# A change to a kernel

A Trainium2 kernel in raw Bass. Each change is traced through the code before it is run; then its result is given, and at the end why.

## The inputs

The reference program's inputs, by name, type and shape:

~~~text
x: float32 [128, 32, 128]
cond_1024: float32 [128, 128]
L0_cond_Wm: float32 [128, 768]
L0_cond_bm: float32 [768]
L0_cond_Lam_re: float32 [32]
L0_cond_Lam_im: float32 [32]
L0_cond_B_re: float32 [32, 128]
L0_cond_B_im: float32 [32, 128]
L0_cond_C_re: float32 [128, 32]
L0_cond_C_im: float32 [128, 32]
L0_cond_D_diag: float32 [128]
L0_cond_log_step: float32 [32]
L0_cond_Wc: float32 [128, 256]
L0_cond_bc: float32 [256]
L0_cond_W1: float32 [128, 512]
L0_cond_b1: float32 [512]
L0_cond_W2: float32 [512, 128]
L0_cond_b2: float32 [128]
~~~

## The kernel

This version passes the check below. Parts that the changes do not touch are left out, as marked.

~~~python
from contextlib import ExitStack
import numpy as np
import concourse.bass as bass
from concourse import mybir
ALU = mybir.AluOpType
ACT = mybir.ActivationFunctionType
F32 = mybir.dt.float32
F32R = mybir.dt.float32r
I32 = mybir.dt.int32
STEPS = 4
PAIRS = STEPS // 2
LAST_PARTS = slice(0, STEPS // 2), slice(STEPS // 2, STEPS)
RING = 3
# ... lines 14 to 25 left out
def conditioned_s5_block(nc, x, cond, Wm, bm, Lam_re, Lam_im, B_re, B_im, C_re, C_im, D_diag,
                         log_step, Wc, bc, W1, b1, W2, b2, out):
    NB, L, D = x.shape
    P = Lam_re.shape[0]
    FF = W1.shape[1]
    NC = L // STEPS
    NF = FF // D
    CW = STEPS * D
    HB = NB // 2
    R = 2 * P
    assert NB == D == 128 and P == 32 and CW == PSUM_COLUMNS and NF * D == FF
    with ExitStack() as ctx:
        def sb(name, shape, dt=F32):
            return ctx.enter_context(nc.sbuf_tensor(name, shape, dt))
        def bank(name):
            return ctx.enter_context(nc.psum_tensor(name, [128, PSUM_COLUMNS], F32))
        def sem(name):
            return ctx.enter_context(nc.semaphore(name))
# ... lines 44 to 47 left out
        d_row = sb("d_row", [1, D])
        ones_row = sb("ones_row", [1, 128])
        ident = sb("ident", [128, 128])
        same_part = sb("same_part", [128, R])
        other_part = sb("other_part", [128, R])
        b1_rows = sb("b1_rows", [NF, D])
        b1_col = sb("b1_col", [D, NF])
        w1_sb = sb("w1_sb", [D, FF])
        w1_hi = sb("w1_hi", [D, FF], F32R)
        w1_lo = sb("w1_lo", [D, FF], F32R)
# ... lines 58 to 61 left out
        ones_r = sb("ones_r", [128, 128], F32R)
        scale1T = sb("scale1T", [D, NB])
# ... lines 64 to 72 stand in the diff
        gate_ff = sb("gate_ff", [NB, D])
        lam_rows = sb("lam_rows", [1, 3, 4, P])
        lam = sb("lam", [128, 3])
        series_even = sb("series_even", [128, 4])
        series_odd = sb("series_odd", [128, 4])
        sign = sb("sign", [128, 1])
# ... lines 79 to 84 stand in the diff
        sines = sb("sines", [128, 2])
        b_parts = sb("b_parts", [R, D])
        b_swapped = sb("b_swapped", [R, D])
# ... lines 88 to 95 stand in the diff
        x_sb = sb("x_sb", [NB, NC, CW])
        n1 = sb("n1", [NB, 4, CW])
        x_shifted = sb("x_shifted", [NB, RING, CW])
        skip_part = sb("skip_part", [NB, RING, CW])
        skip = sb("skip", [NB, RING, CW])
        uT = sb("uT", [D, RING, STEPS, NB])
        z = sb("z", [2 * R, NC, PAIRS, NB])
        y1 = sb("y1", [NB, NC, CW])
# ... lines 104 to 117 left out
        p_t1, p_t2, p_b, p_c = bank("p_t1"), bank("p_t2"), bank("p_b"), bank("p_c")
        p_h = [bank("p_h0"), bank("p_h1")]
        p_y = [bank("p_y0"), bank("p_y1")]
        x_landed = [sem(f"x_landed{c}") for c in range(NC)]
        log_step_landed, lam_landed, b_landed, c_landed = (sem("log_step_landed"), sem("lam_landed"), sem("b_landed"),
                                                           sem("c_landed"))
        cond_landed, wmod_a_landed, wmod_landed = sem("cond_landed"), sem("wmod_a_landed"), sem("wmod_landed")
        wc_landed, bm_landed, bc_landed, d_landed = sem("wc_landed"), sem("bm_landed"), sem("bc_landed"), sem("d_landed")
# ... lines 126 to 138 stand in the diff
        modT_in_psum, mod_a_in_psum = sem("modT_in_psum"), sem("mod_a_in_psum")
        mod_b_in_psum, mod_c_in_psum = sem("mod_b_in_psum"), sem("mod_c_in_psum")
        modT_ready, skip_tables_ready = sem("modT_ready"), sem("skip_tables_ready")
        modulation2_ready, ff_tables_ready = sem("modulation2_ready"), sem("ff_tables_ready")
        w1_hi_ready, w1_split = sem("w1_hi_ready"), sem("w1_split")
        b2_hi_ready, b2_split_ready = sem("b2_hi_ready"), sem("b2_split_ready")
        raw_ready, stats_ready = [sem("raw1_ready"), sem("raw2_ready")], [sem("stats1_ready"), sem("stats2_ready")]
        var_eps_ready = [sem("var_eps1_ready"), sem("var_eps2_ready")]
        power_ready = [sem("power1_ready"), sem("power2_ready")]
        rstd_ready = [sem("rstd1_ready"), sem("rstd2_ready")]
        n1_ready, n2_ready = sem("n1_ready"), sem("n2_ready")
        n_in_psum, uT_ready = sem("n_in_psum"), sem("uT_ready")
        b_done, z_ready, c_done = sem("b_done"), sem("z_ready"), sem("c_done")
        x_shifted_ready, skip_part_ready, skip_ready = (sem("x_shifted_ready"), sem("skip_part_ready"),
                                                        sem("skip_ready"))
        gated_ready, y1_ready = sem("gated_ready"), sem("y1_ready")
        w_part_ready, w_ready, w_in_psum = sem("w_part_ready"), sem("w_ready"), sem("w_in_psum")
        v_hi_ready, v_lo_ready = sem("v_hi_ready"), sem("v_lo_ready")
        w1_done, h_ready, w2_done = sem("w1_done"), sem("h_ready"), sem("w2_done")
        gated_ff_ready, y2_ready, stored = sem("gated_ff_ready"), sem("y2_ready"), sem("stored")
        even, odd = slice(0, R), slice(R, 2 * R)
# ... lines 160 to 165 left out
        def _(sp):
            def load_x(c):
                sp.dma_start(x_sb[:, c, :], x[:, c * STEPS:(c + 1) * STEPS, :].rearrange("b s d -> b (s d)")) \
                  .then_inc(x_landed[c], 16)
            def load_lam(source, k, landed):
# ... lines 171 to 179 stand in the diff
                sp.dma_start(table[P:R, :], lower).then_inc(b_landed, 16)
            load_x(1)
            sp.dma_start(wmod[:, 6 * D:8 * D], Wc).then_inc(wc_landed, 16)
            sp.dma_start(c_parts[:, 0::2, :], C_re.rearrange("d (o p) -> d o p", o=1).broadcast_to([D, 2, P])) \
# ... lines 184 to 187 left out
            sp.dma_start(w1_sb[:, :], W1).then_inc(w1_landed, 16)
# ... lines 189 to 202 left out
        def _(pool):
            count = {"const": 0}
            def const_link(ins):
                count["const"] += 1
                ins.then_inc(const_chain, 1)
                pool.wait_ge(const_chain, count["const"])
            def mark(table, offsets):
                for at in offsets:
                    ins = pool.affine_select(out=table[:, :], in_=table[:, :], compare_op=ALU.not_equal, fill=1.0,
                                             base=-at, pattern=[[-1, table.shape[1]]], channel_multiplier=1)
                    if at != offsets[-1]:
                        const_link(ins)
                return ins
            def rstd_of(k, c):
# ... lines 217 to 223 left out
                pool.wait_ge(power_ready[k], c + 1)
                pool.tensor_tensor(norm_bias[k][:, c, :], neg_mean[k][:, c, :], rstd[k][:, c, :], ALU.mult) \
# ... lines 226 to 282 stand in the diff
            for i in range(NC):
                if i + 3 < NC:
                    shift_x(i + 3)
# ... lines 286 to 292 left out
        def _(dve):
            count = {"chain": 0}
            def note(ins):
                count["chain"] += 1
                return ins.then_inc(chain, 1)
            def link(ins):
                note(ins)
                dve.wait_ge(chain, count["chain"])
            cells = iter(range(128))
            def cell(width=1):
                at = [next(cells) for _ in range(width)]
                return small[:, at[0]:at[-1] + 1]
            def raw_stats_of(k, c, js=range(STEPS)):
# ... lines 306 to 313 left out
                if js[-1] == STEPS - 1:
                    ins.then_inc(raw_ready[k], 1)
            def mean_var_of(k, c):
# ... lines 317 to 319 left out
                ins.then_inc(stats_ready[k], 1)
            dve.memset(ones_row[:, :], 1.0).then_inc(ones_ready, 1)
# ... lines 322 to 325 left out
            dve.memset(minus_sign[:, :], -1.0)
            link(dve.memset(c_sign[:, :], -2.0))
            for at in (0, 2 * P):
# ... lines 329 to 335 stand in the diff
            clamped, shifted, whole, f1, f, power = (cell() for _ in range(6))
            f2, f4, s4, s2, s1, f_power = cell(), cell(), cell(4), cell(2), cell(), cell()
# ... lines 338 to 383 left out
            link(dve.tensor_tensor(f2, f, f, ALU.mult))
            note(dve.tensor_tensor(f4, f2, f2, ALU.mult))
            note(dve.scalar_tensor_tensor(s2, s4[:, 1::2], f2, s4[:, 0::2], ALU.mult, ALU.add))
# ... lines 387 to 465 stand in the diff
                dve.tensor_copy(b2_split[0:1, :], b2_hi[0:1, :].bitcast(F32)).then_inc(b2_split_ready, 1)
                dve.tensor_tensor(b2_split[32:33, :], b2_rows[32:33, :], b2_hi[32:33, :].bitcast(F32), ALU.subtract) \
                   .then_inc(b2_split_ready, 1)
            def scale_input(c):
                dve.wait_ge(n_in_psum, c + 1)
                if c == 0:
                    dve.wait_ge(modT_ready, 1)
                if c >= RING:
                    dve.wait_ge(b_done, PAIRS * (c - RING) + 1)
                dve.tensor_tensor(uT[:, c % RING, :, :], steps(p_t1[:, :]), over_steps(scale1T), ALU.mult) \
                   .then_inc(uT_ready, 1)
            def state(c, k):
# ... lines 478 to 494 stand in the diff
                if c >= RING:
                    dve.wait_ge(w_ready, c - RING + 1)
                dve.tensor_tensor(steps(w_part[:, s, :]), steps(n2[:, s, :]), over_steps(scale2), ALU.mult) \
                   .then_inc(w_part_ready, 1)
            def shift_w(c):
                s = c % RING
                if c >= RING:
                    dve.wait_ge(w_in_psum, c - RING + 1)
                dve.wait_ge(w_part_ready, c + 1)
# ... lines 504 to 510 stand in the diff
                    ins = dve.scalar_tensor_tensor(w_part[:, 0, at], y1[:, 0, at], mean_var[1][:, 0, j, 0:1],
                                                   scale2[:, :], ALU.subtract, ALU.mult)
                ins.then_inc(w_part_ready, 1)
            def shift_first_w():
                dve.wait_ge(w_part_ready, 1)
                dve.wait_ge(power_ready[1], 1)
                for j in range(STEPS):
                    at = slice(j * D, (j + 1) * D)
                    ins = dve.scalar_tensor_tensor(w[:, 0, at], w_part[:, 0, at], rstd[1][:, 0, j:j + 1],
                                                   shift2[:, :], ALU.mult, ALU.add)
                ins.then_inc(w_ready, 1)
            def low_v(c):
                s = c % RING
                if c >= RING:
                    dve.wait_ge(w1_done, NF * (c - RING + 1))
                dve.wait_ge(v_hi_ready, c + 1)
                dve.tensor_tensor(v_lo[:, s, :], p_t2[:, :], v_hi[:, s, :].bitcast(F32), ALU.subtract) \
                   .then_inc(v_lo_ready, 1)
# ... lines 529 to 535 left out
            def add_last_ff():
                c = NC - 1
                for k, part in enumerate(LAST_PARTS):
# ... lines 539 to 546 left out
                    dve.tensor_tensor(y2[:, c, at], ff_bank[:, at], y1[:, c, at], ALU.add).then_inc(y2_ready, 1)
            def raw1(c):
                raw_stats_of(0, c)
            def mean1(c):
                mean_var_of(0, c)
            def raw2(c):
                raw_stats_of(1, c)
# ... lines 554 to 587 stand in the diff
                    state(i + 2, 1)
                if i + 1 < NC:
# ... lines 590 to 607 left out
        def _(act):
# ... lines 609 to 630 left out
            def high_v(c):
                act.wait_ge(w_in_psum, c + 1)
                if c >= RING:
                    act.wait_ge(w1_done, NF * (c - RING + 1))
                nc.scalar.copy(v_hi[:, c % RING, :], p_t2[:, :]).then_inc(v_hi_ready, 1)
            def gelu(f, c):
                if f == 0 and c >= 2:
                    act.wait_ge(w2_done, c - 1)
                act.wait_ge(w1_done, NF * c + f + 1)
                nc.scalar.activation(h[:, c % 2, f, :], p_h[f % 2][:, :], ACT.Gelu_apprx_tanh,
                                     bias=b1_col[:, f:f + 1]).then_inc(h_ready, 1)
            act.wait_ge(ones_ready, 1)
            nc.scalar.activation(first_sine[:, :], ones_row[:, 0:1], ACT.Sin)
            act.wait_ge(condT_in_psum, 1)
            nc.scalar.copy(condT[:, :], p_b[:, 0:NB]).then_inc(condT_ready, 1)
# ... lines 646 to 655 stand in the diff
                nc.scalar.activation(cT_pair[rows, k * D:(k + 1) * D], p_y[0][rows, 0:D], ACT.Identity,
# ... lines 657 to 676 stand in the diff
                    norm2(i + 1)
                gelu(1, i)
# ... lines 679 to 685 left out
        def _(pe):
            def turn(dst, src, k):
                return pe.transpose(dst, src, ident[0:k, 0:k])
            def warm(free_bank, times):
                for _ in range(times):
                    pe.matmul(free_bank[:, 0:D], ident[:, :], ident[:, :], start=True, stop=True)
            def modulation(dst, first, width, bias_landed):
                pe.matmul(dst, condT[:, :], wmod[:, first:first + width], start=True, stop=False)
                pe.wait_ge(bias_landed, 16)
                return pe.matmul(dst, ones_row[:, :], mod_bias[:, first:first + width], start=False, stop=True)
            def modulation_by_feature(dst, first):
                pe.matmul(dst, wmod[:, first:first + D], condT[:, :], start=True, stop=False)
                pe.wait_ge(bm_landed, 16)
                return pe.matmul(dst, mod_bias[:, first:first + D], ones_row[:, :], start=False, stop=True)
            def turn_n(c):
                if c >= 1:
                    pe.wait_ge(uT_ready, c)
                for j in range(STEPS):
                    pe.wait_ge(n1_ready, STEPS * c + j + 1)
                    last = turn(p_t1[:, j * D:(j + 1) * D], n1[:, c % 4, j * D:(j + 1) * D], NB)
                last.then_inc(n_in_psum, 1)
            def turn_w(c):
                pe.wait_ge(w_ready, c + 1)
                if c >= 1:
                    pe.wait_ge(v_lo_ready, c)
                for j in range(STEPS):
                    last = turn(p_t2[:, j * D:(j + 1) * D], w[:, c % RING, j * D:(j + 1) * D], NB)
# ... lines 713 to 772 stand in the diff
                          b2_split[:, :].unsqueeze(1).to_broadcast([128, width, D]), start=True, stop=False)
            def feed_forward(f, c):
                last_chunk = c == NC - 1
                if f == 0:
                    if c == 0:
                        pe.wait_ge(w2_landed, 16)
# ... lines 779 to 785 stand in the diff
                    if last_chunk:
                        pe.wait_ge(y2_ready, NC - 1)
                        ff_bias(p_y[1 - c % 2], LAST_PARTS[1])
                pe.wait_ge(h_ready, NF * c + f + 1)
                ends = [part.stop - 1 for part in LAST_PARTS] if last_chunk else [STEPS - 1]
                for j in range(STEPS):
                    ff_bank = p_y[1 - c % 2] if last_chunk and j >= LAST_PARTS[1].start else p_y[c % 2]
                    ins = pe.matmul(ff_bank[:, j * D:(j + 1) * D], h[:, c % 2, f, j * NB:(j + 1) * NB],
                                    w2_sb[:, f, :], start=False, stop=(f == NF - 1 and j in ends))
                    if f == NF - 1 and j in ends:
                        ins.then_inc(w2_done, 1)
# ... lines 797 to 799 left out
            turn(p_b[:, 0:NB], cond_sb[:, :], NB).then_inc(condT_in_psum, 1)
            pe.wait_ge(ones_ready, 1)
# ... lines 802 to 860 stand in the diff
                hidden(2, i)
                feed_forward(1, i)
                if i + 2 < NC:
                    state_outputs(i + 2)
                hidden(3, i)
# ... lines 866 to 874 stand in the diff
_OUTS = [((128, 32, 128), 'float32')]
def kernel(**inputs):
# ... lines 877 to 892 left out
~~~

## The check

Each version is built for the chip and then run in the instruction-level simulator with its race detector on. The run must end, and the outputs must be finite and agree with the reference within bounds. A version can fail by a data race, a semaphore race, a deadlock, NaN or inf, wrong values, a read of memory that it has not written, or a refusal by the build. The simulator fills memory that was never written with NaN and refuses most reads of bytes that still belong to an earlier tile.

## Change 1, to the kernel above

~~~diff
--- before.py
+++ after.py
@@ -64,9 +64,17 @@
         shift1T = sb("shift1T", [D, NB])
         gate_a = sb("gate_a", [NB, D])
         gate_d = sb("gate_d", [NB, D])
+        d_rows = sb("d_rows", [NB, D])
+        d_col = sb("d_col", [D, 1])
+        d_diag = sb("d_diag", [D, D])
+        scale1 = sb("scale1", [NB, D])
+        shift1 = sb("shift1", [NB, D])
         skip_scale = sb("skip_scale", [NB, D])
         skip_shift = sb("skip_shift", [NB, D])
         scale_ff = sb("scale_ff", [NB, D])
+        scale_c = sb("scale_c", [NB, D])
+        shift_c = sb("shift_c", [NB, D])
+        shift_ff = sb("shift_ff", [NB, D])
         scale2 = sb("scale2", [NB, D])
         shift2a = sb("shift2a", [NB, D])
         shift2 = sb("shift2", [NB, D])
@@ -79,6 +87,8 @@
         minus_sign = sb("minus_sign", [128, 1])
         c_sign = sb("c_sign", [128, 1])
         small = sb("small", [128, 128])
+        lam_bar = sb("lam_bar", [128, 2, 2])
+        re_sq, im_sq, re_im = (sb(name, [128, 1]) for name in ("re_sq", "im_sq", "re_im"))
         first_sine = sb("first_sine", [1, 1])
         first_gelu = sb("first_gelu", [1, 1])
         angles = sb("angles", [128, 2])
@@ -88,8 +98,10 @@
         b_bar_part = sb("b_bar_part", [R, 2, D])
         b_bar = sb("b_bar", [R, 2, D])
         bT = sb("bT", [D, 2 * R])
+        bT_odd = sb("bT_odd", [D, 2, R])
         shift_state = sb("shift_state", [2 * R, NB])
         carry_part = sb("carry_part", [128, 2, R])
+        carry_part2 = sb("carry_part2", [128, 2, R])
         carry = sb("carry", [128, 2, R])
         c_parts = sb("c_parts", [D, 4, P])
         cT_pair = sb("cT_pair", [2 * R, 2 * D])
@@ -126,13 +138,17 @@
         w1_landed, w2_landed, b1_landed, b2_landed = (sem("w1_landed"), sem("w2_landed"), sem("b1_landed"),
                                                       sem("b2_landed"))
         const_chain, ident_ready, const_ready = sem("const_chain"), sem("ident_ready"), sem("const_ready")
-        ones_ready, ones_r_ready = sem("ones_ready"), sem("ones_r_ready")
+        ones_ready, ones_r_ready, signs_ready = sem("ones_ready"), sem("ones_r_ready"), sem("signs_ready")
         chain = sem("chain")
         lam_in_psum = sem("lam_in_psum")
         angles_ready, sines_ready = sem("angles_ready"), sem("sines_ready")
         b_bar_ready, bT_in_psum, bT_ready = sem("b_bar_ready"), sem("bT_in_psum"), sem("bT_ready")
         shift_state_in_psum, shift_state_ready = sem("shift_state_in_psum"), sem("shift_state_ready")
-        carry_ready = sem("carry_ready")
+        lam_bar_ready, carry_chain, carry_ready = sem("lam_bar_ready"), sem("carry_chain"), sem("carry_ready")
+        carry_zeroed, d_col_landed, d_diag_ready = sem("carry_zeroed"), sem("d_col_landed"), sem("d_diag_ready")
+        gate_a_in_psum, gate_a_ready, skip_parts_ready = (sem("gate_a_in_psum"), sem("gate_a_ready"),
+                                                          sem("skip_parts_ready"))
+        table_chain = sem("table_chain")
         cT_zeroed, cT_in_psum, cT_ready, b1_col_ready = (sem("cT_zeroed"), sem("cT_in_psum"), sem("cT_ready"),
                                                          sem("b1_col_ready"))
         condT_in_psum, condT_ready = sem("condT_in_psum"), sem("condT_ready")
@@ -171,9 +187,9 @@
                 sp.dma_start(lam_rows[:, k, :, :], source.rearrange("(o g p) -> o g p", o=1, g=1)
                              .broadcast_to([1, 4, P])).then_inc(landed, 16)
             load_lam(log_step, 2, log_step_landed)
-            load_x(0)
             load_lam(Lam_im, 1, lam_landed)
             load_lam(Lam_re, 0, lam_landed)
+            load_x(0)
             sp.dma_start(wmod[:, 2 * D:6 * D], Wm[:, 2 * D:6 * D]).then_inc(wmod_landed, 16)
             for table, upper, lower in ((b_swapped, B_im, B_re), (b_parts, B_re, B_im)):
                 sp.dma_start(table[0:P, :], upper).then_inc(b_landed, 16)
@@ -226,57 +242,92 @@
                     .then_inc(rstd_ready[k], 1)
             def shift_x(c):
                 s = c % RING
-                if c == 0:
-                    pool.wait_ge(skip_tables_ready, 1)
+                if c == 1:
+                    pool.wait_ge(skip_tables_ready, 2)
                 pool.wait_ge(x_landed[c], 16)
-                if c >= RING:
-                    pool.wait_ge(skip_ready, c - RING + 1)
+                if c > RING:
+                    pool.wait_ge(skip_ready, c - RING)
                 pool.tensor_tensor(steps(x_shifted[:, s, :]), steps(x_sb[:, c, :]), over_steps(skip_shift), ALU.add) \
                     .then_inc(x_shifted_ready, 1)
             def scale_skip(c):
                 s = c % RING
-                if c == 0:
-                    pool.wait_ge(skip_tables_ready, 2)
                 pool.wait_ge(n1_ready, STEPS * (c + 1))
-                if c >= RING:
-                    pool.wait_ge(skip_ready, c - RING + 1)
+                if c > RING:
+                    pool.wait_ge(skip_ready, c - RING)
                 pool.tensor_tensor(steps(skip_part[:, s, :]), steps(n1[:, c % 4, :]), over_steps(skip_scale), ALU.mult) \
                     .then_inc(skip_part_ready, 1)
             def add_skip(c):
                 s = c % RING
-                if c >= RING:
+                if c > RING:
                     pool.wait_ge(y1_ready, c - RING + 1)
-                pool.wait_ge(x_shifted_ready, c + 1)
-                pool.wait_ge(skip_part_ready, c + 1)
+                pool.wait_ge(x_shifted_ready, c)
+                pool.wait_ge(skip_part_ready, c)
                 pool.tensor_tensor(skip[:, s, :], skip_part[:, s, :], x_shifted[:, s, :], ALU.add) \
                     .then_inc(skip_ready, 1)
+            def carry_matrices():
+                def link(ins, count):
+                    ins.then_inc(carry_chain, 1)
+                    pool.wait_ge(carry_chain, count)
+                by_row = [R, 2, R]
+                re, im = lam_bar[odd, 0, 0:1], lam_bar[odd, 1, 0:1]
+                pool.wait_ge(lam_bar_ready, 2)
+                pool.tensor_tensor(re_sq[odd, :], re, re, ALU.mult)
+                pool.tensor_tensor(im_sq[odd, :], im, im, ALU.mult)
+                link(pool.tensor_tensor(re_im[odd, :], re, im, ALU.mult), 1)
+                pool.tensor_tensor(lam_bar[odd, 0, 1:2], re_sq[odd, :], im_sq[odd, :], ALU.subtract)
+                link(pool.tensor_tensor(lam_bar[odd, 1, 1:2], re_im[odd, :], re_im[odd, :], ALU.add), 2)
+                pool.tensor_tensor(carry_part[odd, :, :], same_part[odd, :].unsqueeze(1).to_broadcast(by_row),
+                                   lam_bar[odd, 0, :].unsqueeze(2).to_broadcast(by_row), ALU.mult)
+                link(pool.tensor_tensor(carry_part2[odd, :, :], other_part[odd, :].unsqueeze(1).to_broadcast(by_row),
+                                        lam_bar[odd, 1, :].unsqueeze(2).to_broadcast(by_row), ALU.mult), 3)
+                pool.tensor_tensor(carry[odd, :, :], carry_part[odd, :, :], carry_part2[odd, :, :], ALU.add) \
+                    .then_inc(carry_ready, 1)
+            def second_modulation():
+                pool.wait_ge(ff_tables_ready, 1)
+                pool.tensor_tensor(scale2[:, :], scale_c[:, :], scale_ff[:, :], ALU.mult).then_inc(modulation2_ready, 1)
+                pool.tensor_tensor(shift2a[:, :], shift_c[:, :], scale_ff[:, :], ALU.mult).then_inc(table_chain, 1)
+                pool.wait_ge(table_chain, 1)
+                pool.tensor_tensor(shift2[:, :], shift_ff[:, :], shift2a[:, :], ALU.add).then_inc(modulation2_ready, 1)
+            def skip_tables():
+                pool.wait_ge(skip_parts_ready, 1)
+                pool.tensor_tensor(gate_d[:, :], gate_a[:, :], d_rows[:, :], ALU.mult).then_inc(table_chain, 1)
+                pool.wait_ge(table_chain, 2)
+                pool.tensor_tensor(skip_shift[:, :], shift1[:, :], gate_d[:, :], ALU.mult).then_inc(skip_tables_ready, 1)
+                pool.tensor_tensor(skip_scale[:, :], scale1[:, :], gate_d[:, :], ALU.mult).then_inc(skip_tables_ready, 1)
             const_link(pool.memset(ident[:, :], 0.0))
             mark(ident, [0]).then_inc(ident_ready, 1)
             pool.dma_start(d_row[:, :], D_diag.rearrange("(o n) -> o n", o=1)).then_inc(d_landed, 16)
             pool.dma_start(mod_bias[:, 6 * D:8 * D], bc.rearrange("(o n) -> o n", o=1)).then_inc(bc_landed, 16)
+            pool.dma_start(d_col[:, :], D_diag.rearrange("(n o) -> n o", o=1)).then_inc(d_col_landed, 16)
             pool.memset(minus_half[:, :], -0.5)
+            pool.memset(bT_odd[:, 0, :], 0.0)
+            pool.memset(carry[even, :, :], 0.0).then_inc(carry_zeroed, 1)
             pool.memset(same_part[:, :], 0.0)
             const_link(pool.memset(other_part[:, :], 0.0))
-            mark(same_part, [R]).then_inc(const_ready, 1)
-            mark(other_part, [P, 3 * P]).then_inc(const_ready, 1)
+            mark(same_part, [R])
+            const_link(mark(other_part, [P, 3 * P]))
+            pool.wait_ge(signs_ready, 1)
+            pool.tensor_tensor(other_part[:, :], other_part[:, :], minus_sign[:, :].to_broadcast([128, R]), ALU.mult)
             pool.dma_start(b1_rows[:, :], b1.rearrange("(f d) -> f d", f=NF)).then_inc(b1_landed, 16)
+            pool.memset(cT_pair[:, :], 0.0).then_inc(cT_zeroed, 1)
             rstd_of(0, 0)
             for row in (0, 32):
                 pool.dma_start(b2_rows[row:row + 1, :], b2.rearrange("(o n) -> o n", o=1)).then_inc(b2_landed, 16)
-            pool.memset(cT_pair[:, :], 0.0).then_inc(cT_zeroed, 1)
-            shift_x(0)
-            scale_skip(0)
-            add_skip(0)
-            rstd_of(0, 1)
             pool.memset(ones_r[:, :].bitcast(F32), 1.0)
             pool.memset(b2_split[:, :].bitcast(F32), 0.0).then_inc(ones_r_ready, 1)
+            carry_matrices()
+            pool.wait_ge(w1_hi_ready, 1)
+            pool.tensor_tensor(w1_lo[:, :], w1_sb[:, :], w1_hi[:, :].bitcast(F32), ALU.subtract).then_inc(w1_split, 1)
+            second_modulation()
+            rstd_of(0, 1)
+            skip_tables()
+            rstd_of(1, 0)
             shift_x(1)
-            rstd_of(1, 0)
             scale_skip(1)
             add_skip(1)
             rstd_of(0, 2)
+            shift_x(2)
             rstd_of(1, 1)
-            shift_x(2)
             scale_skip(2)
             add_skip(2)
             rstd_of(0, 3)
@@ -329,7 +380,7 @@
                 dve.memset(sign[at:at + P, :], -1.0)
                 dve.memset(minus_sign[at:at + P, :], 1.0)
                 ins = dve.memset(c_sign[at:at + P, :], 2.0)
-            note(ins)
+            ins.then_inc(signs_ready, 1)
             dve.wait_ge(lam_in_psum, 1)
             link(dve.tensor_copy(lam[:, 2:3], p_t1[:, 2:3]))
             lam_re, lam_im, log_dt = (lam[:, k:k + 1] for k in range(3))
@@ -387,79 +438,45 @@
             note(dve.tensor_tensor(f_power, f, power, ALU.mult))
             note(dve.tensor_scalar(power_m1, power, -1.0, None, ALU.add))
             link(dve.reciprocal(inv_norm2, norm2))
-            raw_stats_of(0, 1)
             note(dve.scalar_tensor_tensor(s1, s2[:, 1:2], f4, s2[:, 0:1], ALU.mult, ALU.add))
             note(dve.tensor_tensor(ratio_re, lam_re, inv_norm2, ALU.mult))
             link(dve.tensor_tensor(ratio_im, lam_im, inv_norm2, ALU.mult))
             note(dve.scalar_tensor_tensor(decay, s1, f_power, power, ALU.mult, ALU.add))
             note(dve.scalar_tensor_tensor(decay_m1, s1, f_power, power_m1, ALU.mult, ALU.add))
             sin, sin_half = sines[:, 0:1], sines[:, 1:2]
-            half_sq, cos, cos_m1, num_re, t1, t2, t3, t4, t5, t6, t7 = (cell() for _ in range(11))
-            w_re, im, w_im = cell(4), cell(4), cell(4)
-            q_re, minus_q_im, lam_bar_re, lam_bar_im = w_re[:, 0:1], im[:, 0:1], w_re[:, 2:3], im[:, 2:3]
+            half_sq, cos, cos_m1, num_re, t1, t2, t3, t4 = (cell() for _ in range(8))
+            w_re, im, w_im = cell(2), cell(2), cell(2)
+            q_re, minus_q_im = w_re[:, 0:1], im[:, 0:1]
+            lam_bar_re, lam_bar_im = lam_bar[:, 0, 0:1], lam_bar[:, 1, 0:1]
             dve.wait_ge(sines_ready, 1)
-            link(dve.tensor_tensor(half_sq, sin_half, sin_half, ALU.mult))
+            note(dve.tensor_tensor(half_sq, sin_half, sin_half, ALU.mult))
+            dve.tensor_tensor(lam_bar_im, decay, sin, ALU.mult).then_inc(lam_bar_ready, 1)
+            dve.wait_ge(chain, count["chain"])
             note(dve.tensor_scalar(cos, half_sq, -2.0, 1.0, ALU.mult, ALU.add))
             note(dve.tensor_scalar(cos_m1, half_sq, -2.0, None, ALU.mult))
-            link(dve.tensor_tensor(lam_bar_im, decay, sin, ALU.mult))
-            note(dve.scalar_tensor_tensor(num_re, decay_m1, cos, cos_m1, ALU.mult, ALU.add))
+            dve.wait_ge(lam_bar_ready, 1)
             note(dve.tensor_tensor(t1, lam_bar_im, ratio_im, ALU.mult))
             link(dve.tensor_tensor(t2, lam_bar_im, ratio_re, ALU.mult))
+            dve.tensor_tensor(lam_bar_re, decay, cos, ALU.mult).then_inc(lam_bar_ready, 1)
+            link(dve.scalar_tensor_tensor(num_re, decay_m1, cos, cos_m1, ALU.mult, ALU.add))
             note(dve.scalar_tensor_tensor(minus_q_im, num_re, ratio_im, t2, ALU.mult, ALU.subtract))
-            note(dve.scalar_tensor_tensor(q_re, num_re, ratio_re, t1, ALU.mult, ALU.add))
-            link(dve.tensor_tensor(lam_bar_re, decay, cos, ALU.mult))
+            link(dve.scalar_tensor_tensor(q_re, num_re, ratio_re, t1, ALU.mult, ALU.add))
             note(dve.tensor_tensor(t3, lam_bar_im, minus_q_im, ALU.mult))
+            dve.wait_ge(lam_bar_ready, 2)
             note(dve.tensor_tensor(t4, lam_bar_re, minus_q_im, ALU.mult))
-            link(dve.tensor_scalar(w_im[:, 0:1], minus_q_im, sign[:, :], None, ALU.mult))
+            note(dve.tensor_scalar(w_im[:, 0:1], minus_q_im, sign[:, :], None, ALU.mult))
+            dve.wait_ge(b_landed, 4 * 16)
+            dve.wait_ge(chain, count["chain"])
             note(dve.scalar_tensor_tensor(w_re[:, 1:2], q_re, lam_bar_re, t3, ALU.mult, ALU.add))
-            link(dve.scalar_tensor_tensor(im[:, 1:2], q_re, lam_bar_im, t4, ALU.mult, ALU.subtract))
-            note(dve.tensor_tensor(t5, lam_bar_im, lam_bar_im, ALU.mult))
-            link(dve.tensor_scalar(w_im[:, 1:2], im[:, 1:2], minus_sign[:, :], None, ALU.mult))
-            dve.wait_ge(b_landed, 4 * 16)
-            for k in range(2):
-                ins = dve.tensor_scalar(b_bar_part[:, k, :], b_swapped[:, :], w_im[0:R, k:k + 1], None, ALU.mult)
-            link(ins)
-            for k in range(2):
-                ins = dve.scalar_tensor_tensor(b_bar[:, k, :], b_parts[:, :], w_re[0:R, k:k + 1], b_bar_part[:, k, :],
-                                               ALU.mult, ALU.subtract)
-            ins.then_inc(b_bar_ready, 1)
-            def gates():
-                dve.wait_ge(mod_b_in_psum, 1)
-                link(dve.tensor_copy(gate_a[:, :], p_h[0][:, 0:D]))
-                link(dve.tensor_tensor(gate_d[:, :], gate_a[:, :], p_h[0][:, 2 * D:3 * D], ALU.mult))
-                dve.wait_ge(mod_a_in_psum, 1)
-                dve.tensor_tensor(skip_shift[:, :], p_y[1][:, 0:D], gate_d[:, :], ALU.mult) \
-                   .then_inc(skip_tables_ready, 1)
-                dve.scalar_tensor_tensor(skip_scale[:, :], p_y[1][:, D:2 * D], 1.0, gate_d[:, :], ALU.add, ALU.mult) \
-                   .then_inc(skip_tables_ready, 1)
-            def carry_matrices():
-                note(dve.tensor_tensor(t6, lam_bar_re, lam_bar_re, ALU.mult))
-                link(dve.tensor_tensor(t7, lam_bar_re, lam_bar_im, ALU.mult))
-                note(dve.tensor_tensor(w_re[:, 3:4], t6, t5, ALU.subtract))
-                link(dve.tensor_tensor(im[:, 3:4], t7, t7, ALU.add))
-                link(dve.tensor_scalar(w_im[:, 2:4], im[:, 2:4], minus_sign[:, :], None, ALU.mult))
-                dve.wait_ge(const_ready, 2)
-                for k in range(2):
-                    ins = dve.tensor_scalar(carry_part[odd, k, :], same_part[odd, :], w_re[odd, 2 + k:3 + k], None,
-                                            ALU.mult)
-                link(ins)
-                for k in range(2):
-                    ins = dve.scalar_tensor_tensor(carry[odd, k, :], other_part[odd, :], w_im[odd, 2 + k:3 + k],
-                                                   carry_part[odd, k, :], ALU.mult, ALU.add)
-                ins.then_inc(carry_ready, 1)
-            def second_modulation():
-                dve.wait_ge(ff_tables_ready, 1)
-                note(dve.scalar_tensor_tensor(scale2[:, :], p_h[1][:, 2 * D:3 * D], 1.0, scale_ff[:, :],
-                                              ALU.add, ALU.mult))
-                link(dve.tensor_tensor(shift2a[:, :], p_h[1][:, 3 * D:4 * D], scale_ff[:, :], ALU.mult))
-                dve.tensor_tensor(shift2[:, :], p_h[0][:, D:2 * D], shift2a[:, :], ALU.add) \
-                   .then_inc(modulation2_ready, 1)
-            def low_w1(f):
-                tile = slice(f * D, (f + 1) * D)
-                if f == 0:
-                    dve.wait_ge(w1_hi_ready, 1)
-                dve.tensor_tensor(w1_lo[:, tile], w1_sb[:, tile], w1_hi[:, tile].bitcast(F32), ALU.subtract) \
-                   .then_inc(w1_split, 1)
+            note(dve.scalar_tensor_tensor(im[:, 1:2], q_re, lam_bar_im, t4, ALU.mult, ALU.subtract))
+            link(dve.tensor_scalar(b_bar_part[:, 0, :], b_swapped[:, :], w_im[0:R, 0:1], None, ALU.mult))
+            note(dve.tensor_scalar(w_im[:, 1:2], im[:, 1:2], minus_sign[:, :], None, ALU.mult))
+            dve.scalar_tensor_tensor(b_bar[:, 0, :], b_parts[:, :], w_re[0:R, 0:1], b_bar_part[:, 0, :],
+                                     ALU.mult, ALU.subtract).then_inc(b_bar_ready, 1)
+            dve.wait_ge(chain, count["chain"])
+            link(dve.tensor_scalar(b_bar_part[:, 1, :], b_swapped[:, :], w_im[0:R, 1:2], None, ALU.mult))
+            dve.scalar_tensor_tensor(b_bar[:, 1, :], b_parts[:, :], w_re[0:R, 1:2], b_bar_part[:, 1, :],
+                                     ALU.mult, ALU.subtract).then_inc(b_bar_ready, 1)
             def split_b2():
                 dve.wait_ge(b2_hi_ready, 1)
                 dve.wait_ge(ones_r_ready, 1)
@@ -478,17 +495,20 @@
                 if c == 0 and k == 0:
                     dve.wait_ge(shift_state_ready, 1)
                 dve.wait_ge(b_done, PAIRS * c + k + 1)
-                inputs = p_t2 if c == 0 and k == 0 else p_b
-                dve.tensor_tensor(z[:, c, k, :], inputs[:, k * NB:(k + 1) * NB], shift_state[:, :], ALU.add) \
+                dve.tensor_tensor(z[:, c, k, :], p_b[:, k * NB:(k + 1) * NB], shift_state[:, :], ALU.add) \
                    .then_inc(z_ready, 1)
             def gate_state(c):
                 dve.wait_ge(c_done, c + 1)
+                if c == 0:
+                    dve.wait_ge(gate_a_ready, 1)
                 dve.tensor_tensor(steps(p_c[:, :]), steps(p_c[:, :]), over_steps(gate_a), ALU.mult) \
                    .then_inc(gated_ready, 1)
             def add_state(c):
-                dve.wait_ge(skip_ready, c + 1)
+                if c >= 1:
+                    dve.wait_ge(skip_ready, c)
+                skipped = x_sb[:, 0, :] if c == 0 else skip[:, c % RING, :]
                 dve.wait_ge(gated_ready, c + 1)
-                dve.tensor_tensor(y1[:, c, :], p_c[:, :], skip[:, c % RING, :], ALU.add).then_inc(y1_ready, 1)
+                dve.tensor_tensor(y1[:, c, :], p_c[:, :], skipped, ALU.add).then_inc(y1_ready, 1)
             def scale_w(c):
                 s = c % RING
                 dve.wait_ge(n2_ready, c)
@@ -504,7 +524,7 @@
                 dve.tensor_tensor(steps(w[:, s, :]), steps(w_part[:, s, :]), over_steps(shift2), ALU.add) \
                    .then_inc(w_ready, 1)
             def scale_first_w():
-                dve.wait_ge(modulation2_ready, 1)
+                dve.wait_ge(modulation2_ready, 2)
                 dve.wait_ge(stats_ready[1], 1)
                 for j in range(STEPS):
                     at = slice(j * D, (j + 1) * D)
@@ -554,34 +574,30 @@
             def mean2(c):
                 mean_var_of(1, c)
             scale_input(0)
-            carry_matrices()
+            state(0, 0)
+            raw1(1)
+            state(0, 1)
             mean1(1)
-            state(0, 0)
-            gates()
-            state(0, 1)
-            raw1(2)
-            second_modulation()
-            scale_input(1)
             gate_state(0)
             add_state(0)
             raw2(0)
             mean2(0)
+            scale_first_w()
+            raw1(2)
+            shift_first_w()
+            scale_input(1)
+            mean1(2)
             state(1, 0)
-            mean1(2)
+            low_v(0)
             state(1, 1)
-            scale_first_w()
-            for f in range(NF):
-                low_w1(f)
-            shift_first_w()
+            split_b2()
             gate_state(1)
             add_state(1)
             raw2(1)
             mean2(1)
-            low_v(0)
             scale_input(2)
             raw1(3)
             mean1(3)
-            split_b2()
             for i in range(NC):
                 if i + 2 < NC:
                     state(i + 2, 0)
@@ -646,10 +662,14 @@
             act.wait_ge(modT_in_psum, 1)
             nc.scalar.copy(shift1T[:, :], p_y[0][:, 0:NB])
             nc.scalar.activation(scale1T[:, :], p_y[0][:, NB:2 * NB], ACT.Identity, bias=1.0).then_inc(modT_ready, 1)
+            act.wait_ge(gate_a_in_psum, 1)
+            nc.scalar.copy(gate_a[:, :], p_h[0][:, 0:D]).then_inc(gate_a_ready, 1)
             act.wait_ge(angles_ready, 1)
             nc.scalar.activation(sines[:, :], angles[:, :], ACT.Sin).then_inc(sines_ready, 1)
             norm1(0)
             nc.scalar.activation(first_gelu[:, :], ones_row[:, 0:1], ACT.Gelu_apprx_tanh)
+            act.wait_ge(d_col_landed, 16)
+            nc.scalar.activation(d_diag[:, :], ident[:, :], ACT.Identity, scale=d_col[:, :]).then_inc(d_diag_ready, 1)
             act.wait_ge(cT_zeroed, 1)
             act.wait_ge(cT_in_psum, 1)
             for k, rows in enumerate((even, odd)):
@@ -657,20 +677,29 @@
                                      scale=c_sign[rows, :])
             nc.scalar.copy(b1_col[:, :], p_y[0][:, D:D + NF]).then_inc(cT_ready, 1)
             act.wait_ge(bT_in_psum, 1)
+            nc.scalar.copy(bT_odd[:, 1, :], p_t2[:, even]).then_inc(bT_ready, 1)
             nc.scalar.copy(bT[:, :], p_t2[:, 0:2 * R]).then_inc(bT_ready, 1)
             act.wait_ge(shift_state_in_psum, 1)
             nc.scalar.copy(shift_state[:, :], p_c[:, 0:NB]).then_inc(shift_state_ready, 1)
-            norm1(1)
-            act.wait_ge(mod_c_in_psum, 1)
-            nc.scalar.copy(gate_ff[:, :], p_h[1][:, D:2 * D])
-            nc.scalar.activation(scale_ff[:, :], p_h[1][:, 0:D], ACT.Identity, bias=1.0).then_inc(ff_tables_ready, 1)
             act.wait_ge(w1_landed, 16)
             nc.scalar.copy(w1_hi[:, :], w1_sb[:, :]).then_inc(w1_hi_ready, 1)
-            norm1(2)
+            act.wait_ge(mod_c_in_psum, 1)
+            nc.scalar.activation(scale_ff[:, :], p_h[1][:, 0:D], ACT.Identity, bias=1.0)
+            nc.scalar.activation(scale_c[:, :], p_h[1][:, 2 * D:3 * D], ACT.Identity, bias=1.0)
+            nc.scalar.copy(shift_c[:, :], p_h[1][:, 3 * D:4 * D])
+            nc.scalar.copy(gate_ff[:, :], p_h[1][:, D:2 * D])
+            act.wait_ge(mod_b_in_psum, 1)
+            nc.scalar.copy(shift_ff[:, :], p_h[0][:, D:2 * D]).then_inc(ff_tables_ready, 1)
+            nc.scalar.copy(d_rows[:, :], p_h[0][:, 2 * D:3 * D])
+            act.wait_ge(mod_a_in_psum, 1)
+            nc.scalar.copy(shift1[:, :], p_y[1][:, 0:D])
+            nc.scalar.activation(scale1[:, :], p_y[1][:, D:2 * D], ACT.Identity, bias=1.0).then_inc(skip_parts_ready, 1)
+            norm1(1)
+            high_v(0)
             act.wait_ge(b2_landed, 32)
             nc.scalar.copy(b2_hi[0:1, :], b2_rows[0:1, :])
             nc.scalar.copy(b2_hi[32:33, :], b2_rows[32:33, :]).then_inc(b2_hi_ready, 1)
-            high_v(0)
+            norm1(2)
             for i in range(NC):
                 gelu(0, i)
                 if i + 1 < NC:
@@ -713,60 +742,64 @@
                 last.then_inc(w_in_psum, 1)
             def carry_state(c, k, before, state_before):
                 pe.wait_ge(z_ready, state_before)
-                return pe.matmul(p_b[:, k * NB:(k + 1) * NB], carry[odd, :, :].rearrange("r k p -> r (k p)"), before,
+                return pe.matmul(p_b[:, k * NB:(k + 1) * NB], carry[:, :, :].rearrange("r k p -> r (k p)"), before,
                                  start=False, stop=True)
             def state_inputs(c):
                 pe.wait_ge(uT_ready, c + 1)
                 if c == 0:
-                    pe.wait_ge(bT_ready, 1)
+                    pe.wait_ge(bT_ready, 2)
                 else:
                     pe.wait_ge(z_ready, PAIRS * c)
                 by_pair = uT[:, c % RING, :, :].rearrange("d (k e) b -> d k e b", e=2)
-                if c == 0:
-                    pe.matmul(p_b[:, NB:2 * NB], bT[:, :], by_pair[:, 1, 0, :], start=True, stop=False)
-                    pe.matmul(p_b[odd, NB:2 * NB], bT[:, even], by_pair[:, 1, 1, :], start=False, stop=False)
-                    pe.matmul(p_t2[even, 0:NB], bT[:, even], by_pair[:, 0, 0, :], start=True, stop=True)
-                    pe.matmul(p_t2[odd, 0:NB], bT[:, odd], by_pair[:, 0, 0, :], start=True, stop=False)
-                    pe.matmul(p_t2[odd, 0:NB], bT[:, even], by_pair[:, 0, 1, :], start=False, stop=True) \
-                      .then_inc(b_done, 1)
-                else:
-                    for k in range(PAIRS):
-                        at = slice(k * NB, (k + 1) * NB)
-                        last = pe.matmul(p_b[:, at], bT[:, :], by_pair[:, k, 0, :], start=True, stop=False)
-                        last = pe.matmul(p_b[odd, at], bT[:, even], by_pair[:, k, 1, :], start=False, stop=False)
-                        if k == 0:
-                            carry_state(c, 0, z[odd, c - 1, PAIRS - 1, :], PAIRS * c)
-                    last.then_inc(b_done, 1)
+                for k in range(PAIRS):
+                    at = slice(k * NB, (k + 1) * NB)
+                    first = c == 0 and k == 0
+                    pe.matmul(p_b[:, at], bT[:, :], by_pair[:, k, 0, :], start=True, stop=False)
+                    last = pe.matmul(p_b[:, at], bT_odd[:, :, :].rearrange("d k p -> d (k p)"), by_pair[:, k, 1, :],
+                                     start=False, stop=first)
+                    if c >= 1 and k == 0:
+                        carry_state(c, 0, z[:, c - 1, PAIRS - 1, :], PAIRS * c)
+                last.then_inc(b_done, 1)
             def state_carried(c):
                 if c == 0:
+                    pe.wait_ge(carry_zeroed, 1)
                     pe.wait_ge(carry_ready, 1)
-                carry_state(c, 1, z[odd, c, 0, :], PAIRS * c + 1).then_inc(b_done, 1)
+                carry_state(c, 1, z[:, c, 0, :], PAIRS * c + 1).then_inc(b_done, 1)
             def state_outputs(c):
                 pe.wait_ge(z_ready, PAIRS * (c + 1))
                 if c == 0:
                     pe.wait_ge(cT_ready, 1)
-                    pe.wait_ge(shift_state_ready, 1)
                 else:
                     pe.wait_ge(y1_ready, c)
                 for k in range(PAIRS):
                     last = pe.matmul(p_c[:, 2 * k * D:2 * (k + 1) * D], z[:, c, k, :], cT_pair[:, :],
-                                     start=True, stop=True)
+                                     start=(c > 0), stop=(c > 0 or k == PAIRS - 1))
                 last.then_inc(c_done, 1)
+            def first_skip(js):
+                if js[0] == 0:
+                    pe.wait_ge(d_diag_ready, 1)
+                    pe.wait_ge(shift_state_ready, 1)
+                for j in js:
+                    at = slice(j * D, (j + 1) * D)
+                    pe.matmul(p_c[:, at], uT[:, 0, j, :], d_diag[:, :], start=(j == 0), stop=False)
+                    pe.matmul(p_c[:, at], shift1T[:, :], d_diag[:, :], start=False, stop=False)
             def hidden(f, c):
                 if f == 0:
                     pe.wait_ge(v_hi_ready, c + 1)
-                    pe.wait_ge(v_lo_ready, c + 1)
                     if c == 0:
-                        pe.wait_ge(w1_split, NF)
+                        pe.wait_ge(w1_split, 1)
                 hi, lo = v_hi[:, c % RING, :], v_lo[:, c % RING, :]
                 if NF * c + f >= 2:
                     pe.wait_ge(h_ready, NF * c + f - 1)
                 elif f == 0:
-                    pe.wait_ge(modulation2_ready, 1)
+                    pe.wait_ge(ff_tables_ready, 1)
+                    pe.wait_ge(skip_parts_ready, 1)
                 tile = slice(f * D, (f + 1) * D)
                 pe.matmul(p_h[f % 2][:, :], w1_lo[:, tile], hi, start=True, stop=False)
-                pe.matmul(p_h[f % 2][:, :], w1_hi[:, tile], lo, start=False, stop=False)
-                pe.matmul(p_h[f % 2][:, :], w1_hi[:, tile], hi, start=False, stop=True).then_inc(w1_done, 1)
+                pe.matmul(p_h[f % 2][:, :], w1_hi[:, tile], hi, start=False, stop=False)
+                if f == 0:
+                    pe.wait_ge(v_lo_ready, c + 1)
+                pe.matmul(p_h[f % 2][:, :], w1_hi[:, tile], lo, start=False, stop=True).then_inc(w1_done, 1)
             def ff_bias(ff_bank, part):
                 width = part.stop - part.start
                 pe.matmul(ff_bank[:, part.start * D:part.stop * D].rearrange("p (s d) -> p s d", d=D), ones_r[:, :],
@@ -779,7 +812,7 @@
                         pe.wait_ge(b2_split_ready, 2)
                         pe.wait_ge(cT_ready, 1)
                     elif c == 1:
-                        pe.wait_ge(skip_tables_ready, 2)
+                        pe.wait_ge(skip_parts_ready, 1)
                     else:
                         pe.wait_ge(y2_ready, c - 1)
                     ff_bias(p_y[c % 2], LAST_PARTS[0] if last_chunk else slice(0, STEPS))
@@ -802,59 +835,60 @@
             pe.wait_ge(log_step_landed, 16)
             pe.matmul(p_t1[:, 2:3], lam_rows[:, 2, :, :].rearrange("o g p -> o (g p)"), ones_row[:, 0:1],
                       start=True, stop=True).then_inc(lam_in_psum, 1)
-            warm(p_c, 3)
-            pe.wait_ge(condT_ready, 1)
-            pe.wait_ge(wmod_a_landed, 16)
-            modulation_by_feature(p_y[0][:, 0:NB], 0)
-            modulation_by_feature(p_y[0][:, NB:2 * NB], D).then_inc(modT_in_psum, 1)
+            warm(p_c, 2)
             pe.wait_ge(lam_landed, 32)
             for k in range(2):
                 last = pe.matmul(p_t2[:, k:k + 1], lam_rows[:, k, :, :].rearrange("o g p -> o (g p)"),
                                  ones_row[:, 0:1], start=True, stop=True)
             last.then_inc(lam_in_psum, 1)
-            modulation(p_y[1][:, 0:2 * D], 0, 2 * D, bm_landed).then_inc(mod_a_in_psum, 1)
+            pe.wait_ge(condT_ready, 1)
+            pe.wait_ge(wmod_a_landed, 16)
+            modulation_by_feature(p_y[0][:, 0:NB], 0)
+            modulation_by_feature(p_y[0][:, NB:2 * NB], D).then_inc(modT_in_psum, 1)
             pe.wait_ge(wmod_landed, 16)
-            modulation(p_h[0][:, 0:2 * D], 2 * D, 2 * D, bm_landed)
-            pe.wait_ge(d_landed, 16)
-            pe.matmul(p_h[0][:, 2 * D:3 * D], ones_row[:, :], d_row[:, :], start=True, stop=True) \
-              .then_inc(mod_b_in_psum, 1)
+            modulation(p_h[0][:, 0:D], 2 * D, D, bm_landed).then_inc(gate_a_in_psum, 1)
             pe.wait_ge(wc_landed, 16)
             modulation(p_h[1][:, :], 4 * D, 4 * D, bc_landed).then_inc(mod_c_in_psum, 1)
+            turn_n(0)
             pe.wait_ge(modT_ready, 1)
             pe.wait_ge(c_landed, 32)
             turn(p_y[0][:, 0:D], c_parts[:, :, :].rearrange("d g p -> d (g p)"), D)
             pe.wait_ge(b1_landed, 16)
             turn(p_y[0][:, D:D + NF], b1_rows[:, :], NF).then_inc(cT_in_psum, 1)
-            warm(p_c, 6)
-            turn_n(0)
             warm(p_c, 2)
-            pe.wait_ge(b_bar_ready, 1)
             for k in range(2):
+                pe.wait_ge(b_bar_ready, k + 1)
                 last = turn(p_t2[:, k * R:(k + 1) * R], b_bar[:, k, :], R)
             last.then_inc(bT_in_psum, 1)
+            warm(p_c, 2)
+            pe.wait_ge(bT_ready, 2)
+            pe.matmul(p_c[:, 0:NB], bT[:, :], shift1T[:, :], start=True, stop=False)
+            pe.matmul(p_c[:, 0:NB], bT_odd[:, :, :].rearrange("d k p -> d (k p)"), shift1T[:, :], start=False,
+                      stop=True).then_inc(shift_state_in_psum, 1)
             state_inputs(0)
-            pe.matmul(p_c[even, 0:NB], bT[:, even], shift1T[:, :], start=True, stop=True)
-            pe.matmul(p_c[odd, 0:NB], bT[:, odd], shift1T[:, :], start=True, stop=False)
-            pe.matmul(p_c[odd, 0:NB], bT[:, even], shift1T[:, :], start=False, stop=True) \
-              .then_inc(shift_state_in_psum, 1)
+            first_skip([0, 1])
+            state_carried(0)
+            first_skip([2, 3])
+            state_outputs(0)
+            pe.wait_ge(gate_a_ready, 1)
+            modulation(p_h[0][:, D:2 * D], 3 * D, D, bm_landed)
+            pe.wait_ge(d_landed, 16)
+            pe.matmul(p_h[0][:, 2 * D:3 * D], ones_row[:, :], d_row[:, :], start=True, stop=True) \
+              .then_inc(mod_b_in_psum, 1)
+            modulation(p_y[1][:, 0:2 * D], 0, 2 * D, bm_landed).then_inc(mod_a_in_psum, 1)
+            warm(p_y[0], 6)
             turn_n(1)
-            state_carried(0)
-            warm(p_y[1], 2)
-            state_outputs(0)
             state_inputs(1)
-            warm(p_y[1], 2)
+            turn_w(0)
             state_carried(1)
-            warm(p_y[1], 4)
-            turn_n(2)
             state_outputs(1)
-            warm(p_y[1], 4)
-            turn_w(0)
-            warm(p_y[1], 6)
             for i in range(NC):
                 hidden(0, i)
+                if i == 0:
+                    turn_n(2)
+                hidden(1, i)
                 if i + 2 < NC:
                     state_inputs(i + 2)
-                hidden(1, i)
                 if i + 2 < NC:
                     state_carried(i + 2)
                 feed_forward(0, i)
@@ -866,9 +900,11 @@
                 feed_forward(2, i)
                 if i + 1 < NC:
                     turn_w(i + 1)
-                if i + 3 < NC:
+                if 1 <= i < NC - 3:
                     turn_n(i + 3)
                 feed_forward(3, i)
+                if i == 0:
+                    turn_n(3)
 _INS = ['x', 'cond_1024', 'L0_cond_Wm', 'L0_cond_bm', 'L0_cond_Lam_re', 'L0_cond_Lam_im', 'L0_cond_B_re',
         'L0_cond_B_im', 'L0_cond_C_re', 'L0_cond_C_im', 'L0_cond_D_diag', 'L0_cond_log_step', 'L0_cond_Wc',
         'L0_cond_bc', 'L0_cond_W1', 'L0_cond_b1', 'L0_cond_W2', 'L0_cond_b2']
~~~

### Trace

1. Hunks in order.
- New SBUF tables: `d_rows`, `d_col`, `d_diag`, `scale1`, `shift1`, `scale_c`, `shift_c`, `shift_ff`, `lam_bar`, `bT_odd`, `carry_part2` and others, under 6 KiB per partition.
- Ten new semaphores.
- SP: `load_x(0)` moves behind the Lam loads.
- Pool: skip work starts at chunk 1. It takes over the carry matrices, second modulation, skip tables and `w1_lo`.
- DVE: `signs_ready`, rewritten lam_bar/b_bar chain, `p_b` for state 0, chunk 0 adding `x_sb`, new prologue order.
- ACT: copies `gate_a`, `d_diag`, `bT_odd` and the tables.
- PE: full-width matmuls through `bT_odd` and `carry`, `first_skip` into `p_c`, new order, `turn_n(3)` moved.

2. DVE chain. `lam_bar_im` takes `lam_bar_ready` to 1. The wait on `chain` covers `half_sq`, and `wait_ge(lam_bar_ready, 1)` stands before `t1`. `link(t2)` completes `cos` before `lam_bar_re` (ready = 2). `link(q_re)` covers `minus_q_im`, and the wait for 2 precedes `t4`. The chain wait after `b_landed` covers `t3`, `t4` and `w_im[0]`. `link` of `b_bar_part[:, 0]` covers `w_re[1]` and `im[1]`, and another chain wait covers `w_im[1]`. Each b_bar half increments `b_bar_ready`, and PE waits for `k + 1`. Every read has its wait.

3. Carry on Pool. `lam_bar[odd, 0, 1:2]` becomes re²−im², and `[odd, 1, 1:2]` becomes 2·re·im. The products have shape [64, 2, 64], with row scalars broadcast on the last axis. The old code scaled im by `minus_sign`; now `other_part` is scaled by it, the same product. Does Pool read `minus_sign` too early? `signs_ready` sits on the last DVE memset of the loop, behind both `minus_sign` writes. Does the `other_part` scaling lack its own wait? It rewrites rows in place; links 1 and 2 then wait on later Pool instructions. The Trainium skill (GPSIMD Engine Reference) has each core take its own 16 partitions in sequence, and completion needs all eight, so the later completion covers it.

4. `bT_odd[:, 0, :]` is zeroed by Pool, and the next inc is `carry_zeroed`. PE first reads `bT_odd` in the shift_state matmul, before it waits for `carry_zeroed`. Is that a race? Pool then waits on `const_chain` for later instructions and memsets `cT_pair` with `cT_zeroed`. ACT waits `cT_zeroed` before copying `bT_odd[:, 1, :]`, and PE waits `bT_ready` 2. The path Pool → ACT → PE orders the zeros.

5. Values of the wide matmuls. Columns 0:64 of `bT_odd` are zero and 64:128 are `bT[:, even]`, so odd rows get B1·u0 + B0·u1, as the separate quadrant matmuls gave. `carry[even]` is zero, and `z` is written on all 128 partitions, so the extra K rows add zero. `carry_zeroed` and `carry_ready` are both awaited before the first use.

6. `p_b`, chunk 0. Pair 0: start=True, then stop=True. Pair 1: start=True clears the bank's written bits but not pair 0's data, and stays open. `b_done` = 1, DVE reads columns 0:128, `z_ready` = 1. Only then does `state_carried(0)` write columns 128:256, since `carry_state` waits `z_ready` 1. `b_done` = 2 frees `state(0, 1)`. Chunk 1 waits `z_ready` 2. No PE write overlaps a DVE read of this bank.

7. `first_skip` on `p_c`. It waits `shift_state_ready`, so ACT has finished with `p_c[:, 0:NB]`. At j=0 start=True clears the whole bank. At j=1..3 start=False meets clear bits and overwrites; the `shift1T` matmul then adds. `state_outputs(0)` uses start=False and adds C·z. The skill page on PSUM describes this: one first_mm, later groups on disjoint columns. The sum is D·(scale·n + shift) + C·z, then times `gate_a`, plus `x_sb[:, 0, :]`, which equals the old skip sum.

8. Could `uT` slot 0 be overwritten while `first_skip` reads it? `scale_input(3)` waits only for `b_done` 1, but also for `n_in_psum` 4. PE increments that in `turn_n(3)`, after `first_skip`, and matmuls complete in order. It closes.

9. `d_diag` reads `ident` on ACT with no direct wait. ACT has already passed `condT_in_psum`, which follows PE's transpose through `ident`; the ident wait itself lies in left-out lines. `ident_ready` is still raised on the same `mark`. `d_col` has `d_col_landed`.

10. `p_h` and `p_y` reuse. `gate_a` is copied, `gate_a_ready` = 1, then PE writes `p_h[0][:, D:2 * D]`. `ff_tables_ready` comes after all `p_h[1]` reads and `shift_ff`; `skip_parts_ready` comes after `d_rows` and both `p_y[1]` reads. `hidden(0, 0)` waits both, and feed_forward c=1 waits the latter. `warm(p_y[0], 6)` follows `cT_ready`. `turn_n(0)` overwrites `p_t1`, whose column 2 DVE copied before `angles_ready`, which ACT awaits before `norm1(0)`.

11. Pool tables. `table_chain` reaches 1 then 2, matching its two waits. `scale_first_w` now waits `modulation2_ready` 2, covering both `scale2` and `shift2`. `w1_lo` is one subtract, `w1_split` = 1, and `hidden` waits 1. Operands are all SBUF, which Pool may use.

12. Skip counts. `add_skip(1)` waits 1 and 1, and gives `skip_ready` 1; `add_state(1)` waits 1. Chunk 4 reuses slot 1: it waits `skip_ready` 1 and `y1_ready` 2, the chunk-1 consumers. Chunk 7 waits 4 and 5, for chunk 4. Does a left-out `norm1` wait on `skip_part_ready`? Its lines are left out; a one-lower count would make such a wait later, not earlier.

13. Deadlock run. PE: `turn_n(0)` (ACT `norm1(0)`, Pool `rstd_of(0, 0)`), `b_bar`, `state_carried(0)` (Pool carry, needing only `lam_bar_ready` 2), `state_outputs(0)`, then mod_b and mod_a. ACT's tables feed Pool's `second_modulation` and `skip_tables`, with `rstd_of(0, 1)` between them and `rstd_of(1, 0)` behind. DVE reaches `w_ready` 1 before `scale_input(1)`. PE does `turn_n(1)`, `state_inputs(1)`, `turn_w(0)`, `state_carried(1)`, matching DVE's `state(1, 0)`, `low_v(0)`, `state(1, 1)`. ACT's `high_v(0)` precedes `norm1(2)`, which `turn_n(2)` needs after `hidden(0, 0)`. No cycle in the prologue.

14. Loop. NC = 8: `turn_n(3)` at i=0, then 4 to 7 for i=1..4; none is lost. Moving `turn_n(3)` behind `feed_forward(3, 0)` adds a wait for `h_ready` 4. `hidden(3, 0)` precedes it, and no printed line makes gelu(3, 0) depend on chunk 3's `uT`; lines 679 to 685 are left out.

15. Weighing: nothing remains open in the printed lines. The riskiest new access is PE's read of the zero half of `bT_odd`, closed by ACT's `act.wait_ge(cT_zeroed, 1)` before `bT_ready`. The forecast is a pass, with a residue for the unprinted loop lines.

Verdict before the run: it passes the check (chance of passing: 80 in 100).

### Result

The version failed with a data race.

~~~text
RaceCondition: Single-core race (core 0)
READ(small) without proper synchronization with prior op WRITE(small) which is DVE instruction #68, but this READ is only synchronized with DVE instructions through #67.
Prior Instruction I-418 : DVE TensorScalarPtr wait:S[chain]>=41 out=[dt.float32@small_set+43:[[128, 128], [1, 1]]] in=[dt.float32@small_set+41:[[128, 128], [1, 1]], dt.float32@small_set+42:[[128, 128], [1, 1]], dt.float32@small_set+31:[[128, 128], [1, 1]]] op0=AluOpType.mult reverse0=False op1=AluOpType.add reverse1=False apply_transpose=False is_tensor_scalar_addr=False is_scalar_tensor_tensor=True is_tensor_tensor_scan=False negate_second_output=False  update:S[chain]++1
Current Instruction I-422 : DVE TensorTensor out=[dt.float32@lam_bar_set+2:[[4, 128], [1, 1]]] in=[dt.float32@small_set+43:[[128, 128], [1, 1]], dt.float32@sines_set:[[2, 128], [1, 1]]] op=AluOpType.mult  update:S[lam_bar_ready]++1
~~~

## Trying a fix

The prior write, I-418, is `decay`: it waits for `chain` 41, the link of `ratio_im`, and raises it to 42, writing `small+43`. `decay_m1` makes 43. The current read, I-422, is `lam_bar_im`, with `sines` as its other input. DVE is only synchronized through #67, while `decay` is #68, because `sines_ready` says nothing of it. The change turned `link` of `half_sq` into `note` and put `lam_bar_im` in front of the chain wait; formerly that link covered `decay`. Step 2 checked the later reads and missed this one. A `chain` wait of at least 42 must precede `lam_bar_im`. Placed before `half_sq`, it gives 43 and leaves the two products without a wait between them, as the change intended. The remaining printed reads up to the second `b_bar` half have waits.

~~~diff
--- before.py
+++ after.py
@@ -450,4 +450,5 @@
             lam_bar_re, lam_bar_im = lam_bar[:, 0, 0:1], lam_bar[:, 1, 0:1]
             dve.wait_ge(sines_ready, 1)
+            dve.wait_ge(chain, count["chain"])
             note(dve.tensor_tensor(half_sq, sin_half, sin_half, ALU.mult))
             dve.tensor_tensor(lam_bar_im, decay, sin, ALU.mult).then_inc(lam_bar_ready, 1)
~~~

The added wait asks for `chain` 43, raised by `decay_m1` behind `decay`, so both are finished before `lam_bar_im` reads `decay`. All counted increments come earlier on the same engine, so no deadlock and no changed count arises. The later wait still covers `half_sq`. The run stopped early, so a fault in the Pool tables, the `p_c` groups or the left-out loop lines may have been hidden; that is the main risk. Chance of passing: 77 in 100.

The patched version failed with a data race.

~~~text
RaceCondition: Serialization hazard (Pool instruction with Q7 core 4 reading SBUF partitions 64-79 then Pool instruction with Q7 core 0 reading SBUF partitions 64-79): the earlier instruction is Pool instruction #25 and engine Pool is only synchronized with Pool instructions through #24 when the current instruction issues; two Q7 cores both reading, or both writing, the same 16 SBUF partitions at the same time can corrupt data and hang the Pool engine (seen on trn2 hardware). Make the Pool engine wait for the earlier instruction's completion before it issues the current one.
Earlier instruction:
I-129 :  PL TensorTensor wait:S[power1_ready]>=1 out=[dt.float32@norm_bias1_set:[[32, 128], [1, 4]]] in=[dt.float32@neg_mean1_set:[[32, 128], [1, 4]], dt.float32@rstd1_set:[[32, 128], [1, 4]]] op=AluOpType.mult  update:S[rstd1_ready]++1
Current instruction:
[cut]
~~~

### A second try, on top of the first

The first fault is gone; one that it hid now shows. Instruction #25, I-129, is the last multiply of `rstd_of(0, 0)`: it spans 128 partitions, so core 4 reads 64-79. The current instruction is cut. From the order it is likely the `re_sq` product: `odd` starts at 64, so core 0 serves 64-79. `lam_bar_ready` says nothing of #25, and Pool is synchronized through #24. The change set this off by moving the carry matrices to Pool. The `ones_r` memset in between has core 4 write where core 0 then writes. Waiting for `ones_r_ready`, on the last memset, covers all of them. The way back has the same slip: the `carry` sum runs on cores 0-3 and full-width `w1_lo` follows, so `carry_ready` must be awaited. Inside `carry_matrices` every operand starts at 64.

~~~diff
--- before.py
+++ after.py
@@ -316,5 +316,7 @@
             pool.memset(ones_r[:, :].bitcast(F32), 1.0)
             pool.memset(b2_split[:, :].bitcast(F32), 0.0).then_inc(ones_r_ready, 1)
+            pool.wait_ge(ones_r_ready, 1)
             carry_matrices()
+            pool.wait_ge(carry_ready, 1)
             pool.wait_ge(w1_hi_ready, 1)
             pool.tensor_tensor(w1_lo[:, :], w1_sb[:, :], w1_hi[:, :].bitcast(F32), ALU.subtract).then_inc(w1_split, 1)
~~~

Both waits ask for counts that earlier Pool instructions raise, so neither can deadlock, and they close each passage between full-width work and the `odd` half. The other printed Pool compute operands start at partition 0. No count or space changes. A further hidden fault in PE's `p_c` groups, in later tables or in left-out loop lines remains possible; that keeps the chance below certainty. Chance of passing: 76 in 100.

The patched version passed the check.

The pass confirms that the three added waits together close both faults; the `carry_ready` wait was not tested alone, and the patched version was not run on a chip. It is a cure. It gives up the overlap of `half_sq` with `decay_m1`, and of the `carry_matrices` products and `w1_lo` with the Pool work in front of them. Count 42 would have been enough for `decay`. The printed lines show no further place to mend.

## Why change 1 failed

The first rule is that DVE program order does not order a read after a write. The message enforces it, and the Trainium skill (VectorE: DVE Perf Modes) states it. Before the change, `link(dve.tensor_tensor(half_sq, ...))` stood between `decay` and its reader.

On a chip harm from this first fault is unlikely: the same page measured that one intervening DVE op removes the staleness, and `decay_m1` and `half_sq` both intervene. That measurement covers other instruction pairs; this one was not run.

The second rule concerns the Q7 cores. A Pool compute instruction counts them from its operand's start partition, and Pool's program order does not hold one core back for another. Two cores may therefore be on the same 16 partitions at once, which the second message says can corrupt data and hang the engine on trn2. Only a wait that covers the earlier instruction's completion, or an explicit drain, separates them; such a wait may count a later Pool instruction, as the wait for `ones_r_ready` does. Before the change the carry matrices ran on DVE, so these products were not on Pool at all.

The trace in hindsight. Step 2 went wrong. It closed with "Every read has its wait", having listed `half_sq`, `t1`, `cos` and `lam_bar_re` among others, but never asked which wait covers `decay` when `lam_bar_im` reads it. The diff showed the `link` turned into a `note` and the new chain wait placed after the read.

Step 3 rests on a wrong premise, that each core keeps its own 16 partitions whatever the operand. The `other_part` scaling starts at partition 0, while `carry_part2[odd, ...]` starts at 64, so different cores write and read those rows. Its finding on that data still stands, because the later waits on `carry_chain` need all eight cores, each past the earlier scaling. But the premise hid the second fault: the step never compared the cores at the entry to `carry_matrices`, nor did step 11 at `w1_lo` after it.

Step 4 holds, and so does what step 15 says of `bT_odd`: it is ordered by `cT_zeroed` and `bT_ready`. Step 15's "nothing remains open in the printed lines" is false, because both faults were open there, and the forecast of a pass fell with it.

To carry over. When a change turns a `link` into a `note` or moves an instruction ahead of a chain wait, take each operand of the moved instruction, find the DVE line that wrote it, and check that an explicit drain stands between the two, or a wait that counts the increment of that line or of a later DVE compute instruction; `wait_ge(sines_ready, 1)` stood between `decay` and `lam_bar_im` and covered nothing of `decay`. When work moves to Pool, compare its start partitions with those of every earlier Pool instruction that no wait yet covers, not only the one in front, and do the same for the Pool work that follows. See that a wait stands wherever different cores would both read or both write the same 16 partitions.
